# A change to a kernel

A Trainium2 kernel in raw Bass. Each change is traced through the code before it is run; then its result is given, and at the end why.

## The inputs

The reference program's inputs, by name, type and shape:

~~~text
x: float32 [2, 1024, 256]
ctx_1024: float32 [2, 77, 256]
mask_BxS2_bk0: bool [2, 77]
g_xattn: float32 [1]
g_ffn: float32 [1]
L0_xattn_W: float32 [256, 256]
L0_xattn_b: float32 [256]
L0_ffn_w_router: float32 [256, 8]
L0_ffn_fc1_w: float32 [8, 256, 512]
L0_ffn_fc2_w: float32 [8, 256, 256]
L0_ffn_gate_w: float32 [256, 512]
L0_ffn_up_w: float32 [256, 512]
L0_ffn_down_w: float32 [512, 256]
~~~

## The kernel

This version passes the check below. Parts that the changes do not touch are left out, as marked.

~~~python
import concourse.bass as bass
from concourse import mybir
from contextlib import ExitStack
F32 = mybir.dt.float32
F32R = mybir.dt.float32r
BF16 = mybir.dt.bfloat16
I32 = mybir.dt.int32
U8 = mybir.dt.uint8
ALU = mybir.AluOpType
ACT = mybir.ActivationFunctionType
X = mybir.AxisListType.X
P = 128
B, S, D = 2, 1024, 256
J = 77
E, I = 8, 256
F = 512
TOK = B * S
NT = TOK // P
TB = S // P
NG = 8
GT = NT // NG
GN = GT * P
K = D // P
FC = F // P
NS = 4
SN = TOK // NS
ST = SN // P
UNITS = NS * FC
REGION = TOK + P
PAD_ROW = E * REGION
ROW = D + 4
N_TILES = (2 * TOK + E * (P - 1)) // P
NOWHERE = 1.0e6
BIG = 1.0e30
EPS = 1e-5
SCH = 6
WCH = 3 * E
CHUNKS = SCH + WCH
SLOTS = 4
LOADS = 8
SMALL = 2 + K + K * E
NH = 2
HT = NT // NH
IN_A = 7
HELD = 2
U0 = UNITS - HELD
BY_DVE = range(IN_A, IN_A + 5)
LATER = {3: 1, 4: 1, 5: 1, 6: 1, 7: 1, 8: 1, 9: 2, 10: 2, 11: 4, 12: 4}
ORDER = list(range(SCH + 8)) + list(range(SCH + 12, CHUNKS)) + list(range(SCH + 8, SCH + 12))
def build(nc, x, ctx_t, ctx_in, mask, small, W_t, chunks, out):
    rows = nc.dram_tensor("rows", [PAD_ROW + P, ROW], F32).ap()
    parts = nc.dram_tensor("parts", [2 * TOK, D], F32).ap()
    x_v = x.rearrange("b (p t) d -> b p t d", t=TB)
    out_v = out.rearrange("b (p t) d -> b p t d", t=TB)
    parts_v = parts.rearrange("(k b p t) d -> k b p t d", k=2, b=B, t=TB)
    with ExitStack() as ctx:
        here = [16640]
        def at_byte(name, shape, dt, byte):
            return nc.alloc_sbuf_tensor_at(name, shape, dt, offset=byte)
        def sb(name, shape, dt=F32):
            n = 1
            for d in shape[1:]:
                n *= d
            n *= 2 if dt is BF16 else 1 if dt is U8 else 4
            h = at_byte(name, shape, dt, here[0])
            here[0] += (n + 31) // 32 * 32
            return h
        def sem(name):
            return ctx.enter_context(nc.semaphore(name))
        ew_hi_at = here[0]
        ew_hi = sb("ew_hi", [P, WCH, 512], F32R)
        ew_lo_at = here[0]
        ew_lo = sb("ew_lo", [P, WCH, 512], F32R)
        sw_at = here[0]
        sw_hi = sb("sw_hi", [P, SCH, 512], F32R)
        sw_lo = sb("sw_lo", [P, SCH, 512], F32R)
        acc = sb("acc", [P, NT, D])
        hrows_at = here[0]
        hrows = sb("hrows", [P, NT, ROW])
# ... lines 80 to 101 left out
        a3 = ew_hi_at + 8 * 2048
        lgx = at_byte("lgx", [P, HT, 2 * E], F32, a3)
        lg = at_byte("lg", [P, HT, E], F32, a3 + 512)
        qa = at_byte("qa", [P, HT, E], F32, a3 + 768)
        oh = at_byte("oh", [P, 2, HT, E], F32, a3 + 1024)
        place = at_byte("place", [P, HT, E], F32, a3 + 1536)
        q = at_byte("q", [P, 2, HT, E], F32, a3 + 1792)
        cmp9 = at_byte("cmp9", [P, N_TILES, E + 1], F32, a3 + 4096)
        cmp9b = at_byte("cmp9b", [P, N_TILES, E + 1], F32, a3 + 4096 + 1408)
# ... lines 111 to 117 left out
        before = sb("before", [P, P], BF16)
# ... lines 119 to 143 left out
        wsm = sb("wsm", [P, 4, NT])
        slotf = sb("slotf", [P, 2, HT])
        slot = sb("slot", [P, NH, 2, HT], I32)
        e_m8 = sb("e_m8", [P, E])
        e_reg = sb("e_reg", [P, E])
        tix = sb("tix", [P, N_TILES])
        e9 = sb("e9", [P, E + 1])
        down3 = sb("down3", [P, SLOTS])
        cnt = sb("cnt", [P, E])
        cnti = sb("cnti", [P, 3, E], I32)
        cum = sb("cum", [P, 5, E])
        turns_f = sb("turns_f", [P, 2, SLOTS])
        turns_i = sb("turns_i", [P, 2, SLOTS], I32)
        turns_n = sb("turns_n", [P, 2, SLOTS], I32)
        t_exp = sb("t_exp", [P, N_TILES])
        t_expm = sb("t_expm", [P, N_TILES])
        t_w = sb("t_w", [P, N_TILES], I32)
        t_off = sb("t_off", [P, N_TILES], I32)
        t_offf = sb("t_offf", [P, N_TILES])
        dst_tmp = sb("dst_tmp", [P, N_TILES])
        dst = sb("dst", [P, N_TILES], I32)
        w_t = sb("w_t", [P, N_TILES])
        pad_rows = sb("pad_rows", [P, ROW])
        assert here[0] <= 229376, here[0]
        bank = [ctx.enter_context(nc.psum_tensor(f"bank{i}", [P, 512], F32)) for i in range(8)]
        GU = ((bank[0], bank[1]), (bank[2], bank[3]))
        BD = ((bank[4], bank[7]), (bank[4], bank[7]), (bank[5], bank[6]), (bank[4], bank[7]))
        BP = (bank[1], bank[7])
        M_H, M_Y, M_A, M_X = (bank[0], bank[1]), (bank[5], bank[6]), bank[3], bank[2]
        names = """const_i const_c const_r const_m stats1 mean1 pre1 rstd1 xn_ready yp_ps yp_r tanh_g tg_half mask_b wr_h wr_l
            xt_ps xt xp_ps xp sc_ps sc_in sc_max sc_exp eT_ps eT mt_ps s_inv coef resid stats2 mean2 pre2 pow2 rstd2 h_ready
            hT_ps ht_h ht_l lg_ps lg_read rt picked rank_ps placed wts wts_second low_second w_sign w_tanh fields slots t_expm scattered pads tb tiles_known
            chunk_h chunk_lp chunk_lv gate_ps up_ps chunk_hv sil prod act_h act_l dn_ps dn_added
            xT_ps xT_h xT_l h1_ps m_sil m_prod aT_ps aT_h aT_l y2_ps y_sb dst_t dst_f w_f
            low_added done last_ps outs""".split()
        s = {n: sem(n) for n in names}
        x_in = [sem(f"x_in{g}") for g in range(NG)]
        small_in, wt_in, yT_in, y_in, mask_in = (sem(n) for n in ("small_in", "wt_in", "yT_in", "y_in", "mask_in"))
        chunk_in = [sem(f"chunk_in{i}") for i in range(CHUNKS // 2)]
        tile_in = [sem(f"tile_in{i}") for i in range(LOADS)]
        part_out = [sem(f"part_out{i}") for i in range(SLOTS)]
        low_in = [sem(f"low_in{g}") for g in range(NS)]
        high_in = [sem(f"high_in{g}") for g in range(NS)]
        def after(eng, name, value):
            if not (isinstance(value, int) and value <= 0):
                eng.wait_ge(s[name], value)
        def bc_mid(ap, n):
            return ap.unsqueeze(1).broadcast_to([ap.shape[0], n, ap.shape[1]])
        def bc_last(ap, n):
            return ap.unsqueeze(2).broadcast_to([ap.shape[0], ap.shape[1], n])
        def at(t3, i):
            return t3[:, bass.ds(i, 1), :].rearrange("p a d -> p (a d)")
        def batch_of(g):
            return g // (NG // B)
        def chunk_bufs(i):
            c = ORDER[i]
            raw_, hi_, lo_ = (sw_raw, sw_hi, sw_lo) if c < SCH else (ew_raw, ew_hi, ew_lo)
            c = c if c < SCH else c - SCH
            return raw_[:, c, :], hi_[:, c, :], lo_[:, c, :]
        def by_pool(i):
            return i < IN_A
        def chunks_at(slot_):
            return 1 if 1 <= slot_ <= IN_A else 0
        def cut_lo(eng, i):
            if i not in BY_DVE:
                after(eng, "chunk_h", i + 1 if i < IN_A else i + 1 - len(BY_DVE))
            raw_, hi_, lo_ = chunk_bufs(i)
            eng.tensor_tensor(out=lo_, in0=raw_, in1=hi_.bitcast(F32), op=ALU.subtract)\
                .then_inc(s["chunk_lp" if by_pool(i) else "chunk_lv"], 1)
        block = ctx.enter_context(nc.Block())
        @block.sync
        def _(sp):
            def load_x(g):
                b, t = g // (NG // B), GT * (g % (NG // B))
                sp.dma_start(acc[:, GT * g:GT * g + GT, :], x_v[b, :, t:t + GT, :]).then_inc(x_in[g], 16)
            load_x(0)
            sp.dma_start(sm[:], small).then_inc(small_in, 16)
            sp.dma_start(mrow[:], mask).then_inc(mask_in, 16)
            load_x(1)
            sp.wait_ge(x_in[0], 16)
            for g in range(2, NG):
                load_x(g)
            for i in range(0, CHUNKS, 2):
                c = ORDER[i]
                to = sw_raw[:, c:c + 2, :] if c < SCH else ew_raw[:, c - SCH:c - SCH + 2, :]
                sp.dma_start(to, chunks[c:c + 2].rearrange("c p n -> p c n")).then_inc(chunk_in[i // 2], 16)
            after(sp, "const_r", 6)
            sp.dma_start(rows[PAD_ROW:PAD_ROW + P, :], pad_rows[:]).then_inc(s["pads"], 16)
            after(sp, "tb", 2)
            for e in range(E):
                c = sp.value_load(cnti[0:1, 0, e:e + 1], min_val=0, max_val=TOK)
                sp.dma_start(rows[bass.ds(c + e * REGION, P), :], pad_rows[:]).then_inc(s["pads"], 16)
            after(sp, "pads", 16 * (E + 1))
            after(sp, "scattered", 16 * 2 * NT)
            after(sp, "tiles_known", 3)
            for t in range(N_TILES):
                after(sp, "xT_ps", t - LOADS + 1)
                after(sp, "w_f", t - LOADS + 1)
                off = sp.value_load(t_off[0:1, t:t + 1], min_val=0, max_val=PAD_ROW)
                sp.dma_start(hrows[:, t % LOADS, :], rows[bass.ds(off, P), :]).then_inc(tile_in[t % LOADS], 16)
            for part, landed, buf in ((0, low_in, low_buf), (1, high_in, high_buf)):
                least = (TOK if part == 0 else 2 * TOK) // P // SLOTS
                n = [sp.value_load(turns_n[0:1, part, p:p + 1], min_val=16 * least, max_val=16 * N_TILES)
                     for p in range(SLOTS)]
                for p in range(SLOTS):
                    sp.wait_ge(part_out[p], n[p])
                for g in range(NS):
                    b, t = g // (NS // B), ST * (g % (NS // B))
                    sp.dma_start(buf[:, ST * g:ST * g + ST, :], parts_v[part, b, :, t:t + ST, :])\
                        .then_inc(landed[g], 16)
            for p in range(SLOTS):
                sp.wait_ge(part_out[p], 16 * ((N_TILES + SLOTS - 1 - p) // SLOTS))
            for g in range(NS - 1):
                after(sp, "done", g + 1)
                b, t = g // (NS // B), ST * (g % (NS // B))
                sp.dma_start(out_v[b, :, t:t + ST, :], acc[:, ST * g:ST * g + ST, :]).then_inc(s["outs"], 16)
            after(sp, "dn_added", TOK // P)
            sp.dma_start(out_v[B - 1, :, TB - 2:TB, :], acc[:, NT - 2:NT, :]).then_inc(s["outs"], 16)
            after(sp, "outs", 16 * (NS + 1))
        @block.gpsimd
        def _(pool):
            pool.memset(ident[:], 0.0).then_inc(s["const_i"], 1)
            pool.memset(half[:], -0.5).then_inc(s["const_m"], 1)
            pool.wait_ge(s["const_i"], 1)
            pool.affine_select(out=ident[:], in_=ident[:], compare_op=ALU.not_equal, fill=1.0, base=0,
# ... lines 269 to 271 left out
            def rstd(which, sl, ve, mv, nm, rs):
                n = sl.stop - sl.start
                pool.tensor_scalar(ve[:, sl], mv[:, sl, 1], EPS, None, ALU.add).then_inc(s["pre" + which], 1)
                pool.tensor_scalar(nm[:, sl], mv[:, sl, 0], -1.0, None, ALU.mult).then_inc(s["pre" + which], 1)
                pre[which] += 2
                pool.wait_ge(s["pre" + which], pre[which])
                return pool.tensor_tensor(out=rs[:, sl], in0=ve[:, sl], in1=half[:, 0:n], op=ALU.pow)
            def rstd_first(g0, g1):
                pool.wait_ge(s["mean1"], g1)
                rstd("1", slice(GT * g0, GT * g1), ve1, mv1, nm1, rs1).then_inc(s["rstd1"], g1 - g0)
            def norm_first(g):
                after(pool, "rstd1", g + 1)
                after(pool, "xt_ps", g - 1)
                for j in range(GT):
                    i = GT * g + j
                    pool.tensor_scalar(xn[g % 2][:, j, :], acc[:, i, :], nm1[:, i:i + 1], rs1[:, i:i + 1],
                                       ALU.add, ALU.mult).then_inc(s["xn_ready"], 1)
            def rstd_second(g):
                pool.wait_ge(s["mean2"], g + 1)
                sl = slice(GT * g, GT * g + GT)
                rstd("2", sl, ve2, mv2, nm2, rs2).then_inc(s["pow2"], 1)
                pool.wait_ge(s["pow2"], g + 1)
                pool.tensor_tensor(out=nb2[:, sl], in0=nm2[:, sl], in1=rs2[:, sl], op=ALU.mult).then_inc(s["rstd2"], 1)
# ... lines 295 to 304 left out
                                                 (down3, -1, SLOTS, SLOTS - 1, 0)):
                pool.iota(t_[:], pattern=[[step_, n_]], base=base_, channel_multiplier=by_row,
                          allow_small_or_imprecise_dtypes=True).then_inc(s["const_c"], 1)
            pool.iota(hrows[:, :, D].rearrange("p (b t) -> p b t", b=B), pattern=[[S, B], [1, TB]], base=0,
                      channel_multiplier=TB, allow_small_or_imprecise_dtypes=True).then_inc(s["const_r"], 1)
            pool.memset(pad_rows[:, 0:D], 0.0).then_inc(s["const_r"], 1)
            pool.memset(pad_rows[:, D:D + 1], NOWHERE).then_inc(s["const_r"], 1)
            pool.memset(pad_rows[:, D + 1:ROW], 0.0).then_inc(s["const_r"], 3)
            def weigh_first():
                sl = slice(0, HT)
                after(pool, "picked", 1)
                pool.tensor_tensor(out=wsm[:, 0, sl], in0=idx[:, 0, sl], in1=idx[:, 1, sl], op=ALU.subtract)\
                    .then_inc(s["wts"], 1)
                pool.tensor_tensor(out=wsm[:, 1, sl], in0=mx[:, 0, sl], in1=mx[:, 1, sl], op=ALU.subtract)\
                    .then_inc(s["wts"], 1)
                pool.wait_ge(s["wts"], 2)
                pool.tensor_scalar(wsm[:, 2, sl], wsm[:, 0, sl], 0.0, -0.5, ALU.is_lt, ALU.add).then_inc(s["wts"], 1)
                pool.tensor_scalar(wsm[:, 3, sl], wsm[:, 0, sl], 0.0, None, ALU.min).then_inc(s["wts"], 1)
                pool.wait_ge(s["wts"], 4)
                pool.tensor_tensor(out=wsm[:, 2, sl], in0=wsm[:, 2, sl], in1=wsm[:, 1, sl], op=ALU.mult)\
                    .then_inc(s["wts"], 1)
                pool.tensor_tensor(out=hrows[:, sl, D + 1], in0=wsm[:, 3, sl], in1=idx[:, 1, sl], op=ALU.add)\
                    .then_inc(s["fields"], 1)
            def weight_fields(h):
                sl = slice(HT * h, HT * h + HT)
                after(pool, "tg_half", 2)
                after(pool, "w_tanh", h + 1)
                pool.tensor_scalar(hrows[:, sl, D + 2], wsm[:, 3, sl], tgh[:, 0:1], tgh[:, 0:1], ALU.mult, ALU.add)\
                    .then_inc(s["fields"], 1)
                pool.tensor_scalar(hrows[:, sl, D + 3], wsm[:, 3, sl], tgh[:, 1:2], None, ALU.mult)\
                    .then_inc(s["fields"], 1)
            def scatter(h, n0, n1):
                after(pool, "h_ready", HT * (h + 1))
                after(pool, "fields", 3 if h == 0 else 5)
                after(pool, "low_second", h)
                after(pool, "const_r", 6)
                after(pool, "slots", h + 1)
                for n in range(n0, n1):
                    k, i = n % 2, n // 2
                    pool.indirect_dma_start(
                        out=rows, out_offset=bass.IndirectOffsetOnAxis(ap=slot[:, h, k, i:i + 1], axis=0),
                        in_=hrows[:, HT * h + i, :], in_offset=None, bounds_check=PAD_ROW - 1, oob_is_err=False,
                    ).then_inc(s["scattered"], 16)
            done = 0
            for t in range(NG):
                if t in (1, 2, 3):
                    rstd_first(2 * t, 2 * t + 2)
                if 2 <= t + 1 < NG:
                    norm_first(t + 1)
                if 0 <= t - 2:
                    rstd_second(t - 2)
                for i in range(done, done + chunks_at(t)):
                    cut_lo(pool, i)
                done += chunks_at(t)
            rstd_second(NG - 2)
            weigh_first()
            weight_fields(0)
            rstd_second(NG - 1)
            scatter(0, 0, 2 * HT)
            weight_fields(1)
            scatter(1, 0, 2 * HT)
            for t in range(N_TILES):
                after(pool, "dst_f", t + 1)
                after(pool, "y_sb", t + 1)
                pool.indirect_dma_start(
                    out=parts, out_offset=bass.IndirectOffsetOnAxis(ap=dst[:, t:t + 1], axis=0),
                    in_=y_out[:, t % SLOTS, :], in_offset=None, bounds_check=2 * TOK - 1, oob_is_err=False,
                ).then_inc(part_out[t % SLOTS], 16)
        @block.scalar
        def _(a):
            a.dma_start(wt[:], W_t).then_inc(wt_in, 16)
            a.dma_start(yT[:], ctx_t).then_inc(yT_in, 16)
            a.dma_start(y_sb_[:], ctx_in).then_inc(y_in, 16)
            def hi(out_, in_, name):
                return a.activation(out_, in_, ACT.Identity).then_inc(s[name], 1)
            def cut_hi(i):
                a.wait_ge(chunk_in[i // 2], 16)
                if i == BY_DVE.stop:
                    after(a, "mt_ps", NG)
                if i == CHUNKS - 4:
                    after(a, "tiles_known", 3)
                hi(chunk_bufs(i)[1], chunk_bufs(i)[0], "chunk_h")
            a.wait_ge(small_in, 16)
            a.activation(tg[:], sm[:, 0:2], ACT.Tanh).then_inc(s["tanh_g"], 1)
            hi(wr[:, :, 0:E], wr_raw, "wr_h")
            def context_relu():
                after(a, "yp_ps", 1)
                for o in range(K):
                    a.activation(yp[:, o, :], bank[7][:, o * B * J:(o + 1) * B * J], ACT.Relu, bias=bcol[:, o:o + 1])\
                        .then_inc(s["yp_r"], 1)
            def copy_xt(g):
                after(a, "xt_ps", g + 1)
                after(a, "xp_ps", K * (g - 1))
                hi(xt[g % 2][:], bank[0][:], "xt")
            def project_relu(g):
                after(a, "sc_ps", g - 1)
                for o in range(K):
                    after(a, "xp_ps", K * g + o + 1)
                    a.activation(xp[g % 2][:, o, :], BP[o][:, 0:GN], ACT.Relu, bias=bcol[:, o:o + 1])\
                        .then_inc(s["xp"], 1)
            def softmax_exp(g):
                after(a, "sc_max", g + 1)
                for j in range(GT):
                    i = GT * g + j
                    a.activation(s_in[g % 2][:, j, :], s_in[g % 2][:, j, :], ACT.Exp, bias=s_max[:, i:i + 1],
                                 accum_out=s_sum[:, i:i + 1]).then_inc(s["sc_exp"], 1)
            def copy_eT(g):
                after(a, "eT_ps", g + 1)
                after(a, "mt_ps", g - 1)
                hi(eT[g % 2][:], bank[3][0:J, 0:GN], "eT")
            def norm_second(g):
                after(a, "rstd2", g + 1)
                for j in range(GT):
                    i = GT * g + j
                    a.activation(hrows[:, i, 0:D], acc[:, i, :], ACT.Identity, bias=nb2[:, i:i + 1],
                                 scale=rs2[:, i:i + 1]).then_inc(s["h_ready"], 1)
            def turn_h(g):
                after(a, "hT_ps", g + 1)
                hi(ht_hi[:, :, g * GN:(g + 1) * GN], bank[5][:].rearrange("p (k n) -> p k n", k=K), "ht_h")
            def silu(n):
                after(a, "gate_ps", n + 1)
                after(a, "act_l", n - 1)
                a.activation(act[:, n % 2, :], GU[n % 2][0][:], ACT.Silu).then_inc(s["sil"], 1)
            def silu_hi(n):
                after(a, "prod", n + 1)
                after(a, "dn_ps", n - 1)
                hi(act_hi[:, n % 2, :], act[:, n % 2, :], "act_h")
            def weight_tanh(h):
                sl = slice(HT * h, HT * h + HT)
                after(a, "wts" if h == 0 else "wts_second", 5 if h == 0 else 3)
                after(a, "fields", 1)
                a.activation(wsm[:, 3, sl], wsm[:, 2, sl], ACT.Tanh).then_inc(s["w_tanh"], 1)
            done = 0
            for t in range(NG):
                copy_xt(t)
                if t == 0:
                    context_relu()
                if 0 <= t - 3:
                    norm_second(t - 3)
                if 0 <= t - 1:
                    softmax_exp(t - 1)
                project_relu(t)
                if 0 <= t - 1:
                    copy_eT(t - 1)
                if 0 <= t - 3:
                    turn_h(t - 3)
                for i in range(done, done + chunks_at(t)):
                    cut_hi(i)
                done += chunks_at(t)
            norm_second(NG - 3)
            turn_h(NG - 3)
            softmax_exp(NG - 1)
            silu(0)
            copy_eT(NG - 1)
            norm_second(NG - 2)
            turn_h(NG - 2)
            weight_tanh(0)
            silu(1)
            silu_hi(0)
            norm_second(NG - 1)
            silu(2)
            silu_hi(1)
            turn_h(NG - 1)
            silu_hi(2)
            i = BY_DVE.stop
            for n in range(3, U0 - 1):
                silu(n)
                if n == 5:
                    weight_tanh(1)
                for i in range(i, min(i + 2, CHUNKS)):
                    cut_hi(i)
                i = min(i + 1, CHUNKS)
                silu_hi(n)
            def m_x(t, p):
                after(a, "xT_ps", t + 1)
                after(a, "h1_ps", t - 1)
                hi(m_xt_hi[:, p, :], M_X[:, 0:D], "xT_h")
            def m_silu(t, p):
                after(a, "h1_ps", t + 1)
                after(a, "aT_ps", t - 1)
                a.activation(act[:, p, 0:I], M_H[p][:, 0:I], ACT.Silu).then_inc(s["m_sil"], 1)
            def m_a(t, p):
                after(a, "aT_ps", t + 1)
                after(a, "y2_ps", t - 1)
                hi(act_hi[:, p, 0:I], M_A[:, 0:I], "aT_h")
            def m_y(t, p):
                after(a, "y2_ps", t + 1)
                after(a, "w_f", t + 1)
                if t >= SLOTS:
                    a.wait_ge(part_out[t % SLOTS], 16 * (t // SLOTS))
                a.activation(y_out[:, t % SLOTS, :], M_Y[p][:, 0:D], ACT.Identity, scale=w_t[:, t:t + 1])\
                    .then_inc(s["y_sb"], 1)
            silu(U0 - 1)
            m_x(0, 0)
            silu_hi(U0 - 1)
            after(a, "act_l", U0 - 1)
            m_silu(0, 0)
            m_x(1, 1)
            after(a, "act_l", U0)
            m_silu(1, 1)
            m_x(2, 0)
# ... lines 506 to 517 left out
            after(a, "aT_ps", N_TILES)
            silu(U0)
            m_y(N_TILES - 1, (N_TILES - 1) % 2)
            silu_hi(U0)
            silu(U0 + 1)
            silu_hi(U0 + 1)
            after(a, "dn_added", TOK // P - 2)
            a.dma_start(out_v[B - 1, :, TB - ST:TB - 2, :], acc[:, NT - ST:NT - 2, :]).then_inc(s["outs"], 16)
        @block.vector
        def _(v):
            TT, TS, STT = v.tensor_tensor, v.tensor_scalar, v.scalar_tensor_tensor
            def lo(out_, in_, hi_, name):
                return TT(out_, in_, hi_.bitcast(F32), ALU.subtract).then_inc(s[name], 1)
            def stats_first(g):
                v.wait_ge(x_in[g], 16)
                for j in range(GT):
                    v.bn_stats(st1[:, GT * g + j, :], acc[:, GT * g + j, :]).then_inc(s["stats1"], 1)
                v.wait_ge(s["stats1"], GT * g + GT)
                for j in range(GT):
                    ins = v.bn_aggr(mv1[:, GT * g + j, :], st1[:, GT * g + j, :])
                ins.then_inc(s["mean1"], 1)
            def softmax_in(g):
                after(v, "sc_ps", g + 1)
                after(v, "eT_ps", g - 1)
                TT(s_in[g % 2][:], bank[2][:, 0:GT * J].rearrange("p (t j) -> p t j", t=GT),
                   bc_mid(mbias[:, batch_of(g), :], GT), ALU.add).then_inc(s["sc_in"], 1)
                after(v, "sc_in", g + 1)
                v.tensor_reduce(s_max[:, GT * g:GT * g + GT], s_in[g % 2][:], X, ALU.max, negate=True)\
                    .then_inc(s["sc_max"], 1)
            def softmax_out(g):
                sl = slice(GT * g, GT * g + GT)
                after(v, "sc_exp", GT * (g + 1))
                v.reciprocal(s_inv[:, sl], s_sum[:, sl]).then_inc(s["s_inv"], 1)
                after(v, "s_inv", g + 1)
                TS(s_coef[:, sl], s_inv[:, sl], tg[:, 0:1], None, ALU.mult).then_inc(s["coef"], 1)
            def residual(g):
                after(v, "mt_ps", g + 1)
                after(v, "coef", g + 1)
                for j in range(GT):
                    i = GT * g + j
                    STT(out=acc[:, i, :], in0=bank[4][:, j * D:j * D + D], scalar=s_coef[:, i:i + 1], in1=acc[:, i, :],
                        op0=ALU.mult, op1=ALU.add).then_inc(s["resid"], 1)
            def stats_second(g):
                for j in range(GT):
                    after(v, "resid", GT * g + j + 1)
                    v.bn_stats(st2[:, GT * g + j, :], acc[:, GT * g + j, :]).then_inc(s["stats2"], 1)
                after(v, "stats2", GT * g + GT)
                for j in range(GT):
                    ins = v.bn_aggr(mv2[:, GT * g + j, :], st2[:, GT * g + j, :])
                ins.then_inc(s["mean2"], 1)
            def turn_h(g):
                after(v, "ht_h", g + 1)
                sl = slice(g * GN, (g + 1) * GN)
                lo(ht_lo[:, :, sl], bank[5][:].rearrange("p (k n) -> p k n", k=K), ht_hi[:, :, sl], "ht_l")
            def product(n):
                after(v, "sil", n + 1)
                after(v, "up_ps", n + 1)
                TT(act[:, n % 2, :], act[:, n % 2, :], GU[n % 2][1][:], ALU.mult).then_inc(s["prod"], 1)
            def product_lo(n):
                after(v, "act_h", n + 1)
                after(v, "dn_ps", n - 1)
                lo(act_lo[:, n % 2, :], act[:, n % 2, :], act_hi[:, n % 2, :], "act_l")
            def add_down(g):
                after(v, "dn_ps", FC * g + FC if g < NS - 1 else 0)
                for j in range(ST):
                    i = ST * g + j
                    if g == NS - 1:
                        after(v, "last_ps", j // 2 + 1)
                    STT(out=acc[:, i, :], in0=BD[g][j // 2][:, (j % 2) * D:(j % 2) * D + D], scalar=tg[:, 1:2],
                        in1=acc[:, i, :], op0=ALU.mult, op1=ALU.add).then_inc(s["dn_added"], 1)
# ... lines 588 to 595 left out
            TS(tgh[:, 1:2], tg[:, 1:2], -1.0 / TOK, None, ALU.mult).then_inc(s["tg_half"], 1)
            n = {"rt": 0, "tb": 0}
            def then(ins, name="rt"):
                ins.then_inc(s[name], 1)
                n[name] += 1
                v.wait_ge(s[name], n[name])
            def read_logits(h):
                after(v, "lg_ps", (NG // NH) * (h + 1))
                lp = bank[6][:, HT * h * 2 * E:HT * (h + 1) * 2 * E].rearrange("p (t e) -> p t e", e=2 * E)
                v.tensor_copy(lgx[:], lp).then_inc(s["lg_read"], 1)
            def top(h, k):
                sl = slice(HT * h, HT * h + HT)
                then(v.tensor_reduce(mx[:, k, sl], lg[:], X, ALU.max))
                then(TT(qa[:], lg[:], bc_last(mx[:, k, sl], E), ALU.is_equal))
                then(TT(qa[:], qa[:], bc_mid(e_m8[:], HT), ALU.mult))
                then(v.tensor_reduce(idx[:, k, sl], qa[:], X, ALU.min))
                then(TT(oh[:, k], bc_mid(e_m8[:], HT), bc_last(idx[:, k, sl], E), ALU.is_equal))
            def first_choice(h):
                after(v, "lg_read", h + 1)
                then(TT(lg[:], lgx[:, :, 0:E], lgx[:, :, E:2 * E], ALU.add))
                top(h, 0)
            def second_choice(h):
                sl = slice(HT * h, HT * h + HT)
                then(STT(out=lg[:], in0=oh[:, 0], scalar=-BIG, in1=lg[:], op0=ALU.mult, op1=ALU.add))
                top(h, 1)
                TT(pick[:, sl, :], oh[:, 0], oh[:, 1], ALU.add).then_inc(s["picked"], 1)
            def weigh_second():
                sl = slice(HT, NT)
                after(v, "picked", NH)
                TT(wsm[:, 0, sl], idx[:, 0, sl], idx[:, 1, sl], ALU.is_lt).then_inc(s["wts_second"], 1)
                TT(wsm[:, 1, sl], mx[:, 0, sl], mx[:, 1, sl], ALU.subtract).then_inc(s["wts_second"], 1)
                TT(hrows[:, sl, D + 1], idx[:, 0, sl], idx[:, 1, sl], ALU.min).then_inc(s["low_second"], 1)
                after(v, "wts_second", 2)
                STT(out=wsm[:, 2, sl], in0=wsm[:, 0, sl], scalar=-0.5, in1=wsm[:, 1, sl], op0=ALU.add, op1=ALU.mult)\
                    .then_inc(s["wts_second"], 1)
            def slots(h, ps):
                after(v, "rank_ps", h + 1)
                rk = ps[:, 0:HT * E].rearrange("p (t e) -> p t e", e=E)
                TT(place[:], rk, bc_mid(e_reg[:], HT), ALU.add).then_inc(s["placed"], 1)
                after(v, "placed", h + 1)
                then(TT(q[:].rearrange("p k t e -> p k (t e)"), oh[:].rearrange("p k t e -> p k (t e)"),
                        bc_mid(place[:].rearrange("p t e -> p (t e)"), 2), ALU.mult))
                then(v.tensor_reduce(slotf[:], q[:], X, ALU.add))
                v.tensor_copy(slot[:, h], slotf[:]).then_inc(s["slots"], 1)
            def cut_later(u):
                mine = range(BY_DVE.stop, CHUNKS)
                first = sum(m for w, m in LATER.items() if w < u)
                for i in mine[first:first + LATER.get(u, 0)]:
                    cut_lo(v, i)
            def cut_both(i):
                v.wait_ge(chunk_in[i // 2], 16)
                raw_, hi_, _ = chunk_bufs(i)
                v.tensor_copy(hi_, raw_).then_inc(s["chunk_hv"], 1)
                after(v, "chunk_hv", BY_DVE.index(i) + 1)
                cut_lo(v, i)
            for t in range(NG):
                if 0 <= t - 2:
                    residual(t - 2)
                    stats_second(t - 2)
                if 0 <= t - 1:
                    if t == 1:
                        after(v, "mask_b", 1)
                    softmax_in(t - 1)
                if t in (0, 1, 2):
                    stats_first(2 * t + 2)
                    stats_first(2 * t + 3)
                if 0 <= t - 3:
                    cut_both(BY_DVE[t - 3])
                if 0 <= t - 1:
                    softmax_out(t - 1)
                if 0 <= t - 3:
                    turn_h(t - 3)
            after(v, "const_c", 7)
            read_logits(0)
            residual(NG - 2)
            stats_second(NG - 2)
            softmax_in(NG - 1)
            turn_h(NG - 3)
            first_choice(0)
            second_choice(0)
            softmax_out(NG - 1)
            residual(NG - 1)
            stats_second(NG - 1)
            slots(0, bank[7])
            turn_h(NG - 2)
            product(0)
            product_lo(0)
            product(1)
            product_lo(1)
            turn_h(NG - 1)
            product(2)
            product_lo(2)
            read_logits(1)
            first_choice(1)
            product(3)
            second_choice(1)
            product_lo(3)
            cut_later(3)
            weigh_second()
            product(4)
            cut_later(4)
            product_lo(4)
            product(5)
            add_down(0)
            slots(1, bank[5])
            v.tensor_copy(cnt[:], bank[5][:, HT * E:(HT + 1) * E]).then_inc(s["tb"], 1)
            cut_later(5)
            product_lo(5)
            n["tb"] = 1
            v.wait_ge(s["tb"], 1)
            then(v.tensor_copy(cnti[:, 0, :], cnt[:]), "tb")
            then(TS(cnti[:, 1, :], cnt[:], float(P - 1), None, ALU.add), "tb")
            then(TS(cnti[:, 2, :], cnti[:, 1, :], 7, None, ALU.arith_shift_right), "tb")
            then(v.tensor_copy(cum[:, 0, :], cnti[:, 2, :]), "tb")
            product(6)
            for i, d in enumerate((1, 2, 4)):
                v.tensor_copy(cum[:, i + 1, 0:d], cum[:, i, 0:d]).then_inc(s["tb"], 1)
                n["tb"] += 1
                then(TT(cum[:, i + 1, d:E], cum[:, i, d:E], cum[:, i, 0:E - d], ALU.add), "tb")
            for k in range(2):
                TS(turns_f[:, k, :], down3[:], cum[:, 3, E - 2 + k:E - 1 + k], None, ALU.add).then_inc(s["tb"], 1)
            n["tb"] += 2
            product_lo(6)
            cut_later(6)
            v.wait_ge(s["tb"], n["tb"])
            then(v.tensor_copy(turns_i[:], turns_f[:]), "tb")
            TS(turns_n[:], turns_i[:], 2, 4, ALU.arith_shift_right, ALU.logical_shift_left).then_inc(s["tiles_known"], 1)
            then(TT(cmp9[:, :, 0:E], bc_mid(cum[:, 3, :], N_TILES), bc_last(tix[:], E), ALU.is_le), "tb")
            then(v.tensor_reduce(t_exp[:], cmp9[:, :, 0:E], X, ALU.add), "tb")
            TS(t_w[:], t_exp[:], float(E - 1), None, ALU.min).then_inc(s["tiles_known"], 1)
            TS(t_expm[:], t_exp[:], -float(E), None, ALU.add).then_inc(s["t_expm"], 1)
            then(TT(cum[:, 4, :], cum[:, 3, :], cum[:, 0, :], ALU.subtract), "tb")
            product(7)
            then(STT(out=cum[:, 2, :], in0=cum[:, 4, :], scalar=-float(P), in1=e_reg[:], op0=ALU.mult, op1=ALU.add), "tb")
            v.memset(cmp9b[:, :, E], float(PAD_ROW)).then_inc(s["tb"], 1)
            n["tb"] += 1
            then(STT(out=cmp9b[:, :, 0:E], in0=bc_last(tix[:], E), scalar=float(P), in1=bc_mid(cum[:, 2, :], N_TILES),
                     op0=ALU.mult, op1=ALU.add), "tb")
            product_lo(7)
            cut_later(7)
            then(TT(cmp9[:], bc_mid(e9[:], N_TILES), bc_last(t_exp[:], E + 1), ALU.is_equal), "tb")
            then(TT(cmp9b[:], cmp9b[:], cmp9[:], ALU.mult), "tb")
            then(v.tensor_reduce(t_offf[:], cmp9b[:], X, ALU.add), "tb")
            v.tensor_copy(t_off[:], t_offf[:]).then_inc(s["tiles_known"], 1)
            for u in range(8, U0 - 1):
                product(u)
# ... lines 742 to 745 left out
            def m_x(t, p):
                after(v, "xT_h", t + 1)
                lo(m_xt_lo[:, p, :], M_X[:, 0:D], m_xt_hi[:, p, :], "xT_l")
            def m_dst(t):
                i = t % LOADS
                v.wait_ge(tile_in[i], 16 * (t // LOADS + 1))
                after(v, "t_expm", 1)
                TS(dst_tmp[:, t:t + 1], hrows[:, i, D + 1:D + 2], t_expm[:, t:t + 1], float(TOK),
                   ALU.not_equal, ALU.mult).then_inc(s["dst_t"], 1)
                after(v, "dst_t", t + 1)
                TT(dst[:, t:t + 1], dst_tmp[:, t:t + 1], hrows[:, i, D:D + 1], ALU.add).then_inc(s["dst_f"], 1)
                STT(out=w_t[:, t:t + 1], in0=dst_tmp[:, t:t + 1], scalar=hrows[:, i, D + 3:D + 4],
                    in1=hrows[:, i, D + 2:D + 3], op0=ALU.mult, op1=ALU.add).then_inc(s["w_f"], 1)
            def m_prod(t, p):
                after(v, "m_sil", t + 1)
                TT(act[:, p, 0:I], act[:, p, 0:I], M_H[p][:, I:2 * I], ALU.mult).then_inc(s["m_prod"], 1)
            def m_a(t, p):
                after(v, "aT_h", t + 1)
                lo(act_lo[:, p, 0:I], M_A[:, 0:I], act_hi[:, p, 0:I], "aT_l")
# ... lines 765 to 785 left out
            def add_low(g):
                sl = slice(ST * g, ST * g + ST)
                v.wait_ge(low_in[g], 16)
                after(v, "dn_added", ST * min(g + 1, NS - 1))
                TT(acc[:, sl, :], acc[:, sl, :], low_buf[:, sl, :], ALU.add).then_inc(s["low_added"], 1)
            def add_high(g):
                sl = slice(ST * g, ST * g + ST)
                v.wait_ge(high_in[g], 16)
                after(v, "low_added", g + 1)
                TT(acc[:, sl, :], acc[:, sl, :], high_buf[:, sl, :], ALU.add).then_inc(s["done"], 1)
# ... lines 796 to 809 left out
        def _(pe):
            both = lambda h, l, *ix: (h[ix], l[ix])
            full_ = slice(None)
            def mm3(ps, lhs, rhs, n, first=True, last=True, lone=True):
                i, total, ins = 0, 3 * n, None
                for k in range(n):
                    (lh, ll), (rh, rl) = lhs(k), rhs(k)
                    for a, b in ((lh, rh), (lh, rl), (ll, rh)):
                        ins = pe.matmul(ps, a, b, start=first and i == 0, stop=last and i == total - 1,
                                        skip_group_check=not lone)
                        i += 1
                return ins
            after(pe, "const_i", 2)
            for _ in range(14):
                pe.matmul(bank[2][:, 0:P], ident[:], ident[:], start=True, stop=True)
            pe.wait_ge(wt_in, 16)
            pe.wait_ge(yT_in, 16)
            for o in range(K):
                for k in range(K):
                    ins = pe.matmul(bank[7][:, o * B * J:(o + 1) * B * J], wt[:, k, o * P:o * P + P], yT[:, k, :],
                                    start=k == 0, stop=k == K - 1)
            ins.then_inc(s["yp_ps"], 1)
            def turn_x(g):
                after(pe, "xn_ready", GT * (g + 1))
                after(pe, "xt", g)
                for k in range(K):
                    for j in range(GT):
                        ins = pe.transpose(bank[0][:, k * GN + j * P:k * GN + j * P + P],
                                           xn[g % 2][:, j, k * P:(k + 1) * P], ident[:])
                ins.then_inc(s["xt_ps"], 1)
            def project(g):
                after(pe, "xt", g + 1)
                after(pe, "xp", K * g)
                for o in range(K):
                    for k in range(K):
                        ins = pe.matmul(BP[o][:, 0:GN], wt[:, k, o * P:o * P + P], xt[g % 2][:, k, :],
                                        start=k == 0, stop=k == K - 1)
                    ins.then_inc(s["xp_ps"], 1)
            def scores(g):
                after(pe, "xp", K * (g + 1))
                after(pe, "sc_in", g)
                b = batch_of(g)
                for j in range(GT):
                    for k in range(K):
                        ins = pe.matmul(bank[2][:, j * J:(j + 1) * J], xp[g % 2][:, k, j * P:j * P + P],
                                        yp[:, k, b * J:(b + 1) * J], start=k == 0, stop=k == K - 1)
                ins.then_inc(s["sc_ps"], 1)
            def turn_e(g):
                after(pe, "sc_exp", GT * (g + 1))
                after(pe, "eT", g)
                for j in range(GT):
                    ins = pe.transpose(bank[3][0:J, j * P:(j + 1) * P], s_in[g % 2][:, j, :], ident[:])
                ins.then_inc(s["eT_ps"], 1)
            def matched(g):
                after(pe, "eT", g + 1)
                after(pe, "resid", GT * g)
                b = batch_of(g)
                for j in range(GT):
                    ins = pe.matmul(bank[4][:, j * D:j * D + D], eT[g % 2][:, j * P:j * P + P], y_sb_[:, b, :],
                                    start=True, stop=True)
                ins.then_inc(s["mt_ps"], 1)
            def turn_h(g):
                after(pe, "h_ready", GT * (g + 1))
                after(pe, "ht_l", g)
                for k in range(K):
                    for j in range(GT):
                        ins = pe.transpose(bank[5][:, k * GN + j * P:k * GN + j * P + P],
                                           hrows[:, GT * g + j, k * P:(k + 1) * P], ident[:])
                ins.then_inc(s["hT_ps"], 1)
            def router(g):
                after(pe, "ht_l", g + 1)
                for j in range(GT):
                    i = GT * g + j
                    at_ = i * 2 * E
                    for k in range(K):
                        pe.matmul(bank[6][:, at_:at_ + 2 * E], ht_hi[:, k, i * P:(i + 1) * P], wr[:, k, :],
                                  start=k == 0, stop=False, skip_group_check=True)
                        ins = pe.matmul(bank[6][:, at_:at_ + E], ht_lo[:, k, i * P:(i + 1) * P], wr[:, k, 0:E],
                                        start=False, stop=k == K - 1, skip_group_check=True)
                ins.then_inc(s["lg_ps"], 1)
            def rank(h, ps):
                after(pe, "picked", h + 1)
                last = h == NH - 1
                here_ = HT * h
                pe.matmul(ps[:, 0:HT * E], before[:], pick[:, here_:here_ + HT, :].rearrange("p t e -> p (t e)"),
                          start=True, stop=False, skip_group_check=True)
                for j in range(here_ + HT if last else HT - 1):
                    t0 = max(0, j + 1 - here_)
                    t1 = HT + 1 if last else HT
                    ins = pe.matmul(ps[:, t0 * E:t1 * E].rearrange("p (t e) -> p t e", e=E), ones[:],
                                    bc_mid(pick[:, j, :], t1 - t0), start=False, stop=t1 == t0 + 1,
                                    skip_group_check=True)
                ins.then_inc(s["rank_ps"], 1)
            def gate_up(n):
                g, f = n // FC, n % FC
                after(pe, "ht_l", (SN // GN) * (g + 1))
                after(pe, "chunk_lp", 4)
                after(pe, "prod", n - 1)
                for ps, c, name in ((GU[n % 2][0], 0, "gate_ps"), (GU[n % 2][1], 2, "up_ps")):
                    mm3(ps[:], lambda k: both(sw_hi, sw_lo, full_, c + k, slice(f * P, f * P + P)),
                        lambda k: both(ht_hi, ht_lo, full_, k, slice(g * SN, (g + 1) * SN)), K).then_inc(s[name], 1)
            def down(n):
                g, f = n // FC, n % FC
                after(pe, "chunk_lp", SCH)
                after(pe, "act_l", n + 1)
                if f == 0 and g == 2:
                    after(pe, "tb", 1)
                elif f == 0:
                    after(pe, "dn_added", ST * min(g, 2))
                for j in range(ST):
                    ins = mm3(BD[g][j // 2][:, (j % 2) * D:(j % 2) * D + D],
                              lambda k: both(act_hi, act_lo, full_, n % 2, slice(j * P, j * P + P)),
                              lambda k: both(sw_hi, sw_lo, full_, 4 + f // 2, slice((f % 2) * D, (f % 2) * D + D)),
                              1, first=f == 0 and j % 2 == 0, last=f == FC - 1, lone=False)
                    if n == UNITS - 1 and j % 2 == 1:
                        ins.then_inc(s["last_ps"], 1)
                if n < UNITS - 1:
                    ins.then_inc(s["dn_ps"], 1)
# ... lines 928 to 937 left out
                project(t)
                if 0 <= t - 1:
                    turn_e(t - 1)
                if 0 <= t - 3:
                    turn_h(t - 3)
                if 0 <= t - 4:
                    router(t - 4)
                if 0 <= t - 1:
                    matched(t - 1)
            scores(NG - 1)
            turn_h(NG - 3)
            after(pe, "xp", K * NG)
            gate_up(0)
            after(pe, "lg_read", 1)
            router(NG - 4)
            turn_e(NG - 1)
            router(NG - 3)
            matched(NG - 1)
            turn_h(NG - 2)
            after(pe, "eT", NG)
            after(pe, "const_c", 2)
            rank(0, bank[7])
            gate_up(1)
            router(NG - 2)
            gate_up(2)
            turn_h(NG - 1)
            after(pe, "resid", NT)
            after(pe, "placed", 1)
            down(0)
            router(NG - 1)
            for n in range(3, U0 - 1):
                gate_up(n)
                down(n - 2)
                if n == 5:
                    rank(1, bank[5])
            def m_turn_x(t, p):
                i = t % LOADS
                pe.wait_ge(tile_in[i], 16 * (t // LOADS + 1))
                after(pe, "xT_l", t)
                for k in range(K):
                    ins = pe.transpose(M_X[:, k * P:(k + 1) * P], hrows[:, i, k * P:(k + 1) * P], ident[:])
                ins.then_inc(s["xT_ps"], 1)
            def expert_of(t):
                return nc.values_load(t_w[0:1, bass.ds(t, 1)], engines=(mybir.EngineType.PE,), min_val=0,
                                      max_val=E - 1, skip_runtime_bounds_check_because="t_w is held to 0..E-1")
            def weights(e, c, lo_, hi_):
                return tuple(at(w, 3 * e + c)[:, lo_:hi_] for w in (ew_hi, ew_lo))
            def m_up(t, p, e):
                after(pe, "xT_l", t + 1)
                after(pe, "m_prod", t - 1)
                mm3(M_H[p][:], lambda k: both(m_xt_hi, m_xt_lo, full_, p, slice(k * P, k * P + P)),
                    lambda k: weights(e, k, 0, 512), K).then_inc(s["h1_ps"], 1)
            def m_turn_a(t, p):
                after(pe, "m_prod", t + 1)
                after(pe, "aT_l", t)
                for k in range(K):
                    ins = pe.transpose(M_A[:, k * P:(k + 1) * P], act[:, p, k * P:(k + 1) * P], ident[:])
                ins.then_inc(s["aT_ps"], 1)
            def m_down(t, p, e):
                after(pe, "aT_l", t + 1)
                after(pe, "y_sb", t - 1)
                mm3(M_Y[p][:, 0:D], lambda k: both(act_hi, act_lo, full_, p, slice(k * P, k * P + P)),
                    lambda k: weights(e, 2, k * D, k * D + D), K).then_inc(s["y2_ps"], 1)
            after(pe, "slots", NH)
            after(pe, "tb", 1)
            gate_up(U0 - 1)
            after(pe, "sil", U0)
            m_turn_x(0, 0)
            down(U0 - 3)
            after(pe, "chunk_lp", IN_A)
            after(pe, "chunk_lv", CHUNKS - IN_A)
            after(pe, "prod", U0)
            after(pe, "tiles_known", 3)
            e = [expert_of(0)]
            m_up(0, 0, e[0])
# ... lines 1013 to 1041 left out
def kernel(**inputs):
# ... lines 1043 to 1067 left out
    args = [nc.dram_tensor(name, a.shape, _mybir.dt.from_np(a.dtype), kind="ExternalInput").ap()
            for name, a in arrays.items()]
    args.append(nc.dram_tensor("out_0", (2, 1024, 256), _mybir.dt.float32, kind="ExternalOutput").ap())
# ... lines 1071 to 1074 left out
~~~

## The check

Each version is built for the chip and then run in the instruction-level simulator with its race detector on. The run must end, and the outputs must be finite and agree with the reference within bounds. A version can fail by a data race, a semaphore race, a deadlock, NaN or inf, wrong values, a read of memory that it has not written, or a refusal by the build. The simulator fills memory that was never written with NaN and refuses most reads of bytes that still belong to an earlier tile.

## Change 1, to the kernel above

~~~diff
--- before.py
+++ after.py
@@ -45,6 +45,7 @@
 HELD = 2
 U0 = UNITS - HELD
 BY_DVE = range(IN_A, IN_A + 5)
+AHEAD = 2
 LATER = {3: 1, 4: 1, 5: 1, 6: 1, 7: 1, 8: 1, 9: 2, 10: 2, 11: 4, 12: 4}
 ORDER = list(range(SCH + 8)) + list(range(SCH + 12, CHUNKS)) + list(range(SCH + 8, SCH + 12))
 def build(nc, x, ctx_t, ctx_in, mask, small, W_t, chunks, out):
@@ -333,14 +334,15 @@
                     .then_inc(s["fields"], 1)
                 pool.tensor_scalar(hrows[:, sl, D + 3], wsm[:, 3, sl], tgh[:, 1:2], None, ALU.mult)\
                     .then_inc(s["fields"], 1)
-            def scatter(h, n0, n1):
+            def scatter(h):
                 after(pool, "h_ready", HT * (h + 1))
                 after(pool, "fields", 3 if h == 0 else 5)
                 after(pool, "low_second", h)
                 after(pool, "const_r", 6)
                 after(pool, "slots", h + 1)
-                for n in range(n0, n1):
+                for n in range(2 * HT):
                     k, i = n % 2, n // 2
+                    after(pool, "scattered", 16 * (2 * HT * h + n - AHEAD))
                     pool.indirect_dma_start(
                         out=rows, out_offset=bass.IndirectOffsetOnAxis(ap=slot[:, h, k, i:i + 1], axis=0),
                         in_=hrows[:, HT * h + i, :], in_offset=None, bounds_check=PAD_ROW - 1, oob_is_err=False,
@@ -360,9 +362,9 @@
             weigh_first()
             weight_fields(0)
             rstd_second(NG - 1)
-            scatter(0, 0, 2 * HT)
+            scatter(0)
             weight_fields(1)
-            scatter(1, 0, 2 * HT)
+            scatter(1)
             for t in range(N_TILES):
                 after(pool, "dst_f", t + 1)
                 after(pool, "y_sb", t + 1)
@@ -468,9 +470,9 @@
             silu_hi(2)
             i = BY_DVE.stop
             for n in range(3, U0 - 1):
-                silu(n)
                 if n == 5:
                     weight_tanh(1)
+                silu(n)
                 for i in range(i, min(i + 2, CHUNKS)):
                     cut_hi(i)
                 i = min(i + 1, CHUNKS)
@@ -642,6 +644,7 @@
                 first = sum(m for w, m in LATER.items() if w < u)
                 for i in mine[first:first + LATER.get(u, 0)]:
                     cut_lo(v, i)
+                    after(v, "chunk_lv", len(BY_DVE) + mine.index(i) + 1)
             def cut_both(i):
                 v.wait_ge(chunk_in[i // 2], 16)
                 raw_, hi_, _ = chunk_bufs(i)
@@ -694,11 +697,11 @@
             weigh_second()
             product(4)
             cut_later(4)
+            slots(1, bank[5])
+            v.tensor_copy(cnt[:], bank[5][:, HT * E:(HT + 1) * E]).then_inc(s["tb"], 1)
             product_lo(4)
             product(5)
             add_down(0)
-            slots(1, bank[5])
-            v.tensor_copy(cnt[:], bank[5][:, HT * E:(HT + 1) * E]).then_inc(s["tb"], 1)
             cut_later(5)
             product_lo(5)
             n["tb"] = 1
@@ -966,10 +969,10 @@
             down(0)
             router(NG - 1)
             for n in range(3, U0 - 1):
+                if n == 5:
+                    rank(1, bank[5])
                 gate_up(n)
                 down(n - 2)
-                if n == 5:
-                    rank(1, bank[5])
             def m_turn_x(t, p):
                 i = t % LOADS
                 pe.wait_ge(tile_in[i], 16 * (t // LOADS + 1))
~~~

### Trace

1. Hunks in order.
 - `AHEAD = 2` is a new constant.
 - `scatter(h)` drops its range arguments, runs `range(2 * HT)`, and gains a wait on `scattered` before each indirect DMA. Its two calls change to match.
 - ACT: `weight_tanh(1)` moves in front of `silu(5)` (`wsm[:, 3]`, `wts_second`, `fields`).
 - DVE: `cut_later` gains a wait on `chunk_lv`.
 - DVE: `slots(1, bank[5])` and the `cnt` copy move in front of `product_lo(4)` (bank 5, `rank_ps`, `tb`).
 - PE: `rank(1, bank[5])` moves in front of `gate_up(5)` and `down(3)`.

2. `AHEAD` and the scatter range. NT = 16, so HT = 8 and 2 * HT = 16. The old calls passed 0 and 2 * HT, so the same 16 DMAs per half and the same `slot[:, h, k, i:i + 1]` operands result. `AHEAD` exists at module level before use. SP's wait of `16 * 2 * NT` = 512 still equals 32 DMAs times 16.

3. The new wait is `after(pool, "scattered", 16 * (2 * HT * h + n - AHEAD))`. For h = 0, n = 0, 1, 2 give -32, -16 and 0, which `after` skips. n = 3 waits for 16, n = 8 for 96, n = 15 for 208. For h = 1, n = 0 waits for 224 and n = 15 for 464. Before global DMA m, exactly m DMAs have been issued, worth 16m, so every value is reachable and Pool cannot hang on it.

4. Which increments meet the wait? At n = 3, DMAs 0, 1 and 2 have been issued with no wait between them, all with `.then_inc(s["scattered"], 16)`. The threshold 16 is therefore below the 48 outstanding. The Trainium skill's DMA page says nothing orders DMAs across the 16 engines, and that with two DMAs in flight on one semaphore, later completions can fill the count for an earlier one. So 16 may come from DMA 0, from DMA 1, from DMA 2, or from a mixture. The middle trip repeats it: at n = 8 the wait for 96 leaves up to two of eight unfinished, without saying which. The last trip, 464 with 496 issued, is alike. Being on one Pool queue does not repair this, since that page denies that a shared queue orders completions.

5. Does the ambiguity touch data? Each scatter reads its own `hrows` row and writes slots of its own; SP reloads `hrows` only after the full 512. No bytes are misread because of step 4. The fault is confined to the meaning of the semaphore wait, which the check lists separately. By contrast, `tile_in[t % LOADS]` and `part_out[t % SLOTS]` reuse each semaphore only after a wait that covers its preceding DMA.

6. `weight_tanh(1)` earlier on ACT. It waits for `wts_second` 3 and `fields` 1. `weigh_second()` precedes `product(4)` on DVE, and ACT's preceding `silu_hi(4)` already waits for `prod` 5. `fields` 1 comes from `weigh_first`, which needs only `picked` 1 and earlier work. It writes the second half of `wsm[:, 3]`, while `weight_fields(0)` reads the first. Neither cycle nor overlap.

7. `cut_later`'s wait. `mine` is 12..29 and `len(BY_DVE)` is 5. The first trip, i = 12, waits for 6: five from `cut_both` plus its own. i = 20 waits for 14; i = 29 waits for 23, matching PE's `CHUNKS - IN_A` = 23. Only DVE increments `chunk_lv`, and each wait equals everything issued so far, so it is unambiguous.

8. PE and DVE moves. PE reaches `rank(1)` after `gate_up(4)` and `down(2)`, which need `prod` 3 and `act_l` 3. `rank(1)` needs `picked` 2 from `second_choice(1)`, ahead of `product(4)`. DVE's `slots(1)` needs `rank_ps` 2 and does not need the later `down(3)`; `add_down(0)`, which needs `dn_ps` 4, still follows. `gate_up(5)` needs `prod` 4, from `product(3)`. No circle forms.

9. Bank 5 and scratch. Its previous reader, DVE's `turn_h(NG - 1)`, is covered by `router(NG - 1)` waiting for `ht_l` 8. `down(8)` reuses the bank after `tb` 1, which the `cnt` copy raises after the read in `place`. The aliased `oh`, `place` and `q` lie in expert chunks 8..11, overwritten only after `tiles_known` 3. `n["tb"] = 1` still matches the single earlier increment.

10. The moves and the `chunk_lv` wait close. What remains is step 4: from the fourth scatter on, partial-count waits on a semaphore shared by several DMAs in flight. Values should be unaffected, so a detected semaphore race is the forecast; the doubt is whether the detector treats one Pool queue as ordered.

Verdict before the run: it fails with a semaphore race (chance of passing: 22 in 100).

### Result

The version failed with a semaphore race.

~~~text
SemaphoreRace: Pool (I-1184) waits for semaphore $153 scattered >= 16, which can be met by Pool (I-1175) (incremented it to 16) and also by Pool (I-1181) (incremented it to 48): on hardware the wait may pass after either.
~~~

## Trying a fix

Step 4 found this: I-1184 is the wait at n = 3, threshold 16; I-1175, reaching 16, and I-1181, reaching 48, are scatters 0 and 2. Each wait needs a semaphore whose increments it all counts: AHEAD + 1 in rotation keep the three-deep limit, as `part_out` rotates.

~~~diff
--- before.py
+++ after.py
@@ -174,5 +174,5 @@
         names = """const_i const_c const_r const_m stats1 mean1 pre1 rstd1 xn_ready yp_ps yp_r tanh_g tg_half mask_b wr_h wr_l
             xt_ps xt xp_ps xp sc_ps sc_in sc_max sc_exp eT_ps eT mt_ps s_inv coef resid stats2 mean2 pre2 pow2 rstd2 h_ready
-            hT_ps ht_h ht_l lg_ps lg_read rt picked rank_ps placed wts wts_second low_second w_sign w_tanh fields slots t_expm scattered pads tb tiles_known
+            hT_ps ht_h ht_l lg_ps lg_read rt picked rank_ps placed wts wts_second low_second w_sign w_tanh fields slots t_expm pads tb tiles_known
             chunk_h chunk_lp chunk_lv gate_ps up_ps chunk_hv sil prod act_h act_l dn_ps dn_added
             xT_ps xT_h xT_l h1_ps m_sil m_prod aT_ps aT_h aT_l y2_ps y_sb dst_t dst_f w_f
@@ -184,4 +184,5 @@
         tile_in = [sem(f"tile_in{i}") for i in range(LOADS)]
         part_out = [sem(f"part_out{i}") for i in range(SLOTS)]
+        scattered = [sem(f"scattered{i}") for i in range(AHEAD + 1)]
         low_in = [sem(f"low_in{g}") for g in range(NS)]
         high_in = [sem(f"high_in{g}") for g in range(NS)]
@@ -236,5 +237,6 @@
                 sp.dma_start(rows[bass.ds(c + e * REGION, P), :], pad_rows[:]).then_inc(s["pads"], 16)
             after(sp, "pads", 16 * (E + 1))
-            after(sp, "scattered", 16 * 2 * NT)
+            for p in range(AHEAD + 1):
+                sp.wait_ge(scattered[p], 16 * ((2 * NT + AHEAD - p) // (AHEAD + 1)))
             after(sp, "tiles_known", 3)
             for t in range(N_TILES):
@@ -343,9 +345,11 @@
                 for n in range(2 * HT):
                     k, i = n % 2, n // 2
-                    after(pool, "scattered", 16 * (2 * HT * h + n - AHEAD))
+                    m = 2 * HT * h + n
+                    if m > AHEAD:
+                        pool.wait_ge(scattered[m % (AHEAD + 1)], 16 * (m // (AHEAD + 1)))
                     pool.indirect_dma_start(
                         out=rows, out_offset=bass.IndirectOffsetOnAxis(ap=slot[:, h, k, i:i + 1], axis=0),
                         in_=hrows[:, HT * h + i, :], in_offset=None, bounds_check=PAD_ROW - 1, oob_is_err=False,
-                    ).then_inc(s["scattered"], 16)
+                    ).then_inc(scattered[m % (AHEAD + 1)], 16)
             done = 0
             for t in range(NG):
~~~

Before scatter m, its semaphore has received only the m // 3 increments of 16 that the wait counts, so no other DMA can meet it. SP waits for 176, 176 and 160, which are 11, 11 and 10 scatters, 32 in all. The patch needs two more semaphores; from $153 onward the printed lists leave room. The remaining risk is a fault among the moved lines that this race hid, or a left-out use of `scattered`; both look small. Chance of passing: 90 in 100.

The patched version passed the check.

The run confirms that `scattered[m % (AHEAD + 1)]` cures the fault for the check: each wait counts every increment issued so far on its semaphore, and SP's three waits cover all 32 scatters. At most three scatters are now in flight. The shared count did not hold that limit, since a mixture of increments could meet its wait, so the word "keep" in the try is too strong. Only the freedom to go on after whichever scatters finish first is given up. The moved lines passed together, none tested alone, and the patched version was not run on a chip.

## Why change 1 failed

The rule: an increment that a wait does not count, but that could meet it in place of one it counts, must be ordered after the wait or after the increments counted. The message shows it broken, and the Trainium skill's DMA page agrees that DMAs in flight on one semaphore can fill one another's count. Before the change only SP's wait for 512 among the printed lines read `scattered`, and it counted every scatter.

By the code, a chip's data would not be harmed (not run): the wait only throttles and guards no buffer, and SP's wait for the full 512 still precedes the reloads of `hrows`.

On a chip. Only the checker objects to this; by the code and the pages no harm to the result on a chip follows (not run).

The trace in hindsight. Step 4 decided it, and steps 3 and 7 hold on the numbers. Recounted: 96 with 128 issued at n = 8, 208 with 240 at n = 15, then 224 with 256 and 464 with 496 in the second half; `chunk_lv` 6, 14 and 23. One clause of step 4 is too narrow: by the DMA page each engine posts its own +1, so 96 of 128 can be a mixture that leaves more than two of the eight scatters unfinished. Step 5 is wrong that each scatter reads its own `hrows` row: by `k, i = n % 2, n // 2`, two scatters of a half read the same `hrows[:, HT * h + i, :]`. Both only read it, so the step's conclusion stands.

The result settles step 10's doubt for this wait: the detector does not treat one Pool queue as ordering these increments of `scattered`. The failing run does not settle steps 6 to 9. The patched version keeps those moves and the `chunk_lv` wait and passed, which supports them in the simulator only.

Step 4 rests on printed lines and the DMA page; step 7's trips at i = 20 and i = 29 likely come from `cut_later` calls in left-out lines, since the printed calls end with `cut_later(7)`, which cuts i = 16.

To carry over. For each increment that a wait does not count, ask whether it is ordered after the wait or after the increments that the wait counts. If it is ordered after neither, it may meet the wait in their place. DMAs in flight together on one semaphore are such a case when the wait is for less than all of them; one semaphore for each slot in flight, or a wait for the full count, removes the doubt.
